# A change to a kernel

A Trainium2 kernel in Tile for eight cores. Each change is traced through the code before it is run; then its result is given, and at the end why.

## The reference

~~~python
import numpy as np
import jax
import jax.numpy as jnp
def _softmax(x, axis=-1):
    return jax.nn.softmax(x, axis=axis)
def _gelu(x):
    return jax.nn.gelu(x, approximate=True)
def _silu(x):
    return jax.nn.silu(x)
def _sigmoid(x):
    return jax.nn.sigmoid(x)
def _layernorm(x, axis=-1, eps=1e-05):
    m = jnp.mean(x, axis=axis, keepdims=True)
    v = jnp.var(x, axis=axis, keepdims=True)
    return (x - m) / jnp.sqrt(v + eps)
def _scatter_add(tgt, idx, src, axis=0):
    return tgt.at[idx].add(src)
def _segment_sum(src, seg, n):
    return jax.ops.segment_sum(src, seg, n)
kernel_name = 'mk_sandwich_d1_jaxref_r4_fad10a'
def setup_float32(seed: int=0):
    np.random.seed(seed)
    _w = jnp.asarray
    def _L0_attn_setup():
        import jax, jax.numpy as jnp
        import numpy as np
        N_EMBD = 256
        N_HEAD = 16
        HEAD_DIM = N_EMBD // N_HEAD
        LATENT_DIM = N_EMBD // 2
        B, T = (4, 512)
        key = jax.random.key(0)
        ks = jax.random.split(key, 5)
        def init(k, fan_in, fan_out):
            bound = 1.0 / np.sqrt(fan_in)
            return jax.random.uniform(k, (fan_in, fan_out), jnp.float32, -bound, bound)
        return {'x': jax.random.normal(ks[0], (B, T, N_EMBD), jnp.float32), 'Wc_down': init(ks[1], N_EMBD, LATENT_DIM), 'Wq_up': init(ks[2], LATENT_DIM, N_EMBD), 'Wkv_up': init(ks[3], LATENT_DIM, 2 * HEAD_DIM), 'Wc_proj': init(ks[4], N_EMBD, N_EMBD)}
    _L0_attn_in = _L0_attn_setup()
    def _L0_ffn_setup():
        import jax, jax.numpy as jnp
        import numpy as np
        E = 8
        D = 256
        F = 1024
        S, B = (512, 2)
        LN_EPS = 1e-05
        def _moe_forward(input_features, centroids, ln_g, ln_b, W1, b1, W2, b2):
            s, b, d = input_features.shape
            x = jnp.swapaxes(input_features, 0, 1).reshape(-1, d)
            logits = x.astype(jnp.float32) @ centroids.astype(jnp.float32).T
            assign = jnp.argmax(logits, axis=-1)
            onehot = jax.nn.one_hot(assign, E, dtype=x.dtype)
            disp = jnp.einsum('te,td->etd', onehot, x)
            mu = disp.mean(-1, keepdims=True)
            var = disp.var(-1, keepdims=True)
            xn = (disp - mu) * jax.lax.rsqrt(var + LN_EPS)
            xn = xn * ln_g[:, None, :] + ln_b[:, None, :]
            h = jax.nn.relu(jnp.einsum('etd,edf->etf', xn, W1) + b1[:, None, :])
            y = jnp.einsum('etf,efd->etd', h, W2) + b2[:, None, :]
            y = disp + y
            out = jnp.einsum('te,etd->td', onehot, y)
            return jnp.swapaxes(out.reshape(b, s, d), 0, 1)
        key = jax.random.key(0)
        ks = jax.random.split(key, 8)
        scale_in = 1.0 / np.sqrt(D)
        scale_ff = 1.0 / np.sqrt(F)
        return {'input_features': jax.random.normal(ks[0], (S, B, D), dtype=jnp.float32), 'centroids': jax.random.normal(ks[1], (E, D), dtype=jnp.float32) * scale_in, 'ln_g': jnp.ones((E, D), dtype=jnp.float32), 'ln_b': jnp.zeros((E, D), dtype=jnp.float32), 'W1': jax.random.normal(ks[2], (E, D, F), dtype=jnp.float32) * scale_in, 'b1': jax.random.normal(ks[3], (E, F), dtype=jnp.float32) * 0.01, 'W2': jax.random.normal(ks[4], (E, F, D), dtype=jnp.float32) * scale_ff, 'b2': jax.random.normal(ks[5], (E, D), dtype=jnp.float32) * 0.01}
    _L0_ffn_in = _L0_ffn_setup()
    _d = {'L0_attn_x': _L0_attn_in['x'], 'L0_attn_Wc_down': _L0_attn_in['Wc_down'], 'L0_attn_Wq_up': _L0_attn_in['Wq_up'], 'L0_attn_Wkv_up': _L0_attn_in['Wkv_up'], 'L0_attn_Wc_proj': _L0_attn_in['Wc_proj'], 'L0_ffn_centroids': _L0_ffn_in['centroids'], 'L0_ffn_ln_g': _L0_ffn_in['ln_g'], 'L0_ffn_ln_b': _L0_ffn_in['ln_b'], 'L0_ffn_W1': _L0_ffn_in['W1'], 'L0_ffn_b1': _L0_ffn_in['b1'], 'L0_ffn_W2': _L0_ffn_in['W2'], 'L0_ffn_b2': _L0_ffn_in['b2']}
    _x0 = _d['L0_attn_x']
    _d['L0_attn_x'] = jax.random.normal(jax.random.fold_in(jax.random.key(0), 1), (4, 1024, 256), dtype=_x0.dtype)
    del _x0
    return _d
def reference_float32(L0_attn_x, L0_attn_Wc_down, L0_attn_Wq_up, L0_attn_Wkv_up, L0_attn_Wc_proj, L0_ffn_centroids, L0_ffn_ln_g, L0_ffn_ln_b, L0_ffn_W1, L0_ffn_b1, L0_ffn_W2, L0_ffn_b2):
    def _L0_attn_ref(x, Wc_down, Wq_up, Wkv_up, Wc_proj):
        import jax, jax.numpy as jnp
        import numpy as np
        N_EMBD = 256
        N_HEAD = 16
        HEAD_DIM = N_EMBD // N_HEAD
        LATENT_DIM = N_EMBD // 2
        B, T = (4, 512)
        Bsz, Tlen, C = x.shape
        latent = x @ Wc_down
        q = (latent @ Wq_up).reshape(Bsz, Tlen, N_HEAD, HEAD_DIM)
        kv = latent @ Wkv_up
        k, v = (kv[..., :HEAD_DIM], kv[..., HEAD_DIM:])
        scale = 1.0 / np.sqrt(HEAD_DIM)
        att = jnp.einsum('bthd,bsd->bhts', q, k) * scale
        causal = jnp.tril(jnp.ones((Tlen, Tlen), dtype=bool))
        att = jnp.where(causal[None, None], att, -jnp.inf)
        att = jax.nn.softmax(att, axis=-1)
        y = jnp.einsum('bhts,bsd->bthd', att, v).reshape(Bsz, Tlen, C)
        return y @ Wc_proj
    def _L0_ffn_ref(input_features, centroids, ln_g, ln_b, W1, b1, W2, b2):
        import jax, jax.numpy as jnp
        import numpy as np
        E = 8
        D = 256
        F = 1024
        S, B = (512, 2)
        LN_EPS = 1e-05
        def _moe_forward(input_features, centroids, ln_g, ln_b, W1, b1, W2, b2):
            s, b, d = input_features.shape
            x = jnp.swapaxes(input_features, 0, 1).reshape(-1, d)
            logits = x.astype(jnp.float32) @ centroids.astype(jnp.float32).T
            assign = jnp.argmax(logits, axis=-1)
            onehot = jax.nn.one_hot(assign, E, dtype=x.dtype)
            disp = jnp.einsum('te,td->etd', onehot, x)
            mu = disp.mean(-1, keepdims=True)
            var = disp.var(-1, keepdims=True)
            xn = (disp - mu) * jax.lax.rsqrt(var + LN_EPS)
            xn = xn * ln_g[:, None, :] + ln_b[:, None, :]
            h = jax.nn.relu(jnp.einsum('etd,edf->etf', xn, W1) + b1[:, None, :])
            y = jnp.einsum('etf,efd->etd', h, W2) + b2[:, None, :]
            y = disp + y
            out = jnp.einsum('te,etd->td', onehot, y)
            return jnp.swapaxes(out.reshape(b, s, d), 0, 1)
        return _moe_forward(input_features, centroids, ln_g, ln_b, W1, b1, W2, b2)
    x = L0_attn_x
    x = x + _layernorm(_L0_attn_ref(_layernorm(x, axis=-1), L0_attn_Wc_down, L0_attn_Wq_up, L0_attn_Wkv_up, L0_attn_Wc_proj), axis=-1)
    x = x + _layernorm(_L0_ffn_ref(_layernorm(x, axis=-1), L0_ffn_centroids, L0_ffn_ln_g, L0_ffn_ln_b, L0_ffn_W1, L0_ffn_b1, L0_ffn_W2, L0_ffn_b2), axis=-1)
    return x
_drawn_inputs = setup_float32
def setup_float32(seed=0):
    import zlib
    import numpy as np
    out = dict(_drawn_inputs(seed))
    spreads = {'L0_ffn_ln_g': (1.0, 0.2), 'L0_ffn_ln_b': (0.0, 0.311)}
    factors = {'L0_ffn_b1': 22.597, 'L0_ffn_b2': 8.0}
    for name, (base, spread) in spreads.items():
        noise = np.random.default_rng([zlib.crc32(name.encode()), seed]).standard_normal(out[name].shape)
        drawn = base * np.exp(spread * noise) if base else spread * noise
        out[name] = jnp.asarray(drawn.astype(out[name].dtype))
    for name, factor in factors.items():
        out[name] = (out[name] * factor).astype(out[name].dtype)
    return out
def setup_inputs():
    return {k: jnp.asarray(v).astype(jnp.bfloat16) for k, v in setup_float32(0).items()}
def reference(**inputs):
    out = reference_float32(**{k: v.astype(jnp.float32) for k, v in inputs.items()})
    return jax.tree.map(lambda v: v.astype(jnp.bfloat16), out)
~~~

## The kernel

This version passes the check below. Parts that the changes do not touch are left out, as marked.

~~~python
import contextlib
import ml_dtypes
import numpy as np
from concourse import mybir
import concourse.bass as bass
from concourse.libnrt import ArmIdentity
from concourse.kernels.custom_comms.operand import get_peer_info
dt = mybir.dt
AF = mybir.ActivationFunctionType
ALU = mybir.AluOpType
ET = mybir.EngineType
AX = mybir.AxisListType
F32, F16, BF = dt.float32, dt.float16, dt.bfloat16
EPS = 1e-5
GROUPS = [[0, 1], [2, 3]]
CAP = 64
NOV = 3
RANGE2 = 256.0
HIGH = 100000
AHEAD = 2
def input_shard_spec():
    return {"L0_attn_x": (("core_a", "core_b"), None, None)}
def _tables():
    p = np.arange(128)
    ident = np.eye(128)
    upper = (p[:, None] < p[None, :]).astype(np.float64)
    ones = np.ones((128, 128))
    iota = np.tile(np.arange(896)[None], (128, 1))
# ... lines 29 to 37 left out
    const_d = np.tile((512 - 64 - 64 * np.arange(8))[None], (128, 1))
    t16 = np.concatenate([ident, upper, ones, iota, blocks, cols, const_d, p[:, None], perm, blocks2], 1).astype(np.float16)
    offs = {}
    o = 0
# ... lines 42 to 44 left out
    tok = np.array([2 * (i % 64) + i // 64 for i in range(128)])
    mask = np.stack([(tok[:, None] <= 2 * np.arange(64)[None] + a) for a in range(2)]).astype(np.float16) * np.float16(65504)
    col = np.arange(-768, 1024)
    tok2 = 128 * (col // 128) + tok[col % 128]
    mask2 = np.stack([np.where(tok2[None] <= 2 * p[:, None] + a, 0.0, -1e30) for a in range(2)]).astype(ml_dtypes.bfloat16)
    return t16, offs, mask, mask2
def kernel(tc, ins, outs):
# ... lines 52 to 58 left out
    with contextlib.ExitStack() as es:
        cst = es.enter_context(tc.tile_pool(name="cst", bufs=1))
        wk = es.enter_context(tc.tile_pool(name="wk", bufs=2))
        pp = es.enter_context(tc.tile_pool(name="pp", bufs=13))
        ps_s = es.enter_context(tc.tile_pool(name="ps_s", bufs=2, space=bass.MemoryType.PSUM))
        ps_v = es.enter_context(tc.tile_pool(name="ps_v", bufs=1, space=bass.MemoryType.PSUM))
        ps_w = es.enter_context(tc.tile_pool(name="ps_w", bufs=2, space=bass.MemoryType.PSUM))
        pro_es = contextlib.ExitStack()
        pro = pro_es.enter_context(tc.tile_pool(name="pro", bufs=1))
        def psum_v(dtype=F32):
            return ps_v.tile([128, 1024 if dtype == F32 else 2048], dtype, name="v", tag="v")
        PVs = [None, None]
        def psum_s():
            return ps_s.tile([128, 2, 512], F32, name="s", tag="s")
        def psum_w(dtype=F32):
            return ps_w.tile([128, 512 if dtype == F32 else 1024], dtype, name="w", tag="w")
        xt = pro.tile([128, 4, 2, 256], BF, name="xt")
        def load_x(j, eng):
            eng.dma_start(out=xt[:, j], in_=x[0, 256 * j:256 * j + 256, :].rearrange("(p s) d -> p s d", s=2))
        T16 = cst.tile([128, t16.shape[1]], F16, name="T16")
        wc = cst.tile([128, 2, 128], BF, name="wc")
        wq = cst.tile([128, 256], BF, name="wq")
        wkv = cst.tile([128, 32], BF, name="wkv")
# ... lines 82 to 92 left out
        mask = cst.tile([128, 64], F16, name="mask")
        xo = cst.tile([128, 4, 256], BF, name="xo")
        mask2 = pro.tile([128, 1792], BF, name="mask2")
        wp = cst.tile([128, 2, 256], BF, name="wp")
        cen = cst.tile([8, 256], BF, name="cen")
        lng = cst.tile([128, 256], BF, name="lng")
        lnb = cst.tile([128, 256], BF, name="lnb")
        b2 = cst.tile([128, 256], BF, name="b2")
        b1 = cst.tile([128, 1024], BF, name="b1")
        W1 = cst.tile([128, 8, 2, 1024], BF, name="W1")
        W2 = cst.tile([128, 8, 8, 256], BF, name="W2")
        mhalf = cst.tile([128, 8], F32, name="mhalf")
        nc.gpsimd.memset(mhalf[:], -0.5)
        eps = cst.tile([128, 2], F32, name="eps")
        nc.gpsimd.memset(eps[:, 0:1], EPS)
        nc.gpsimd.memset(eps[:, 1:2], EPS * EPS)
        wqp = cst.tile([128, 16, 32], BF, name="wqp")
        wkp = cst.tile([128, 4, 32], BF, name="wkp")
        v_sb = cst.tile([128, 8, 32], F16, name="v_sb")
        def zero(t):
            nc.gpsimd.memset(t.bitcast(dt.uint32), 0)
# ... lines 114 to 132 left out
        def tab(n, rows=128):
            o, w = offs[n]
            return T16[0:rows, o:o + w]
        ident, upper, ones = tab("ident"), tab("upper"), tab("ones")
        xn = pro.tile([128, 4, 2, 256], F16, name="xn")
        xnT = pro.tile([128, 2, 4, 256], F16, name="xnT")
        latT = pro.tile([128, 4, 256], F16, name="latT")
        kT = cst.tile([128, 1024], F16, name="kT")
        qT = cst.tile([128, 4, 512], F16, name="qT")
        kTz = cst.tile([128, 4, 1024], F16, name="kTz")
        sqk = pro.tile([32, 1024], BF, name="sqk")
        sqq = pro.tile([128, 4, 512], BF, name="sqq")
        mv1 = cst.tile([128, 4, 2, 2], F32, name="mv1")
        rs1 = cst.tile([128, 4, 2], F32, name="rs1")
        latv = latT[:].rearrange("l j t -> l (j t)").rearrange("l (b c) -> l b c", c=128)
        def rsqrt(dst, src, on_act):
            if on_act:
                nc.scalar.activation(dst, src, AF.Ln)
                nc.scalar.activation(dst, dst, AF.Exp, scale=-0.5)
            else:
                n = src.shape[-1]
                nc.gpsimd.tensor_tensor(out=dst, in0=src, in1=mhalf[:, 0:n], op=ALU.pow)
        def rsqrt_var(dst, var, on_act):
            if on_act:
                nc.scalar.activation(dst, var, AF.Ln, bias=eps[:, 0:1])
                nc.scalar.activation(dst, dst, AF.Exp, scale=-0.5)
            else:
                nc.vector.tensor_scalar(dst, var, EPS, None, op0=ALU.add)
                rsqrt(dst, dst, False)
        def copy(dst, src, on_act):
            if on_act:
                nc.scalar.copy(out=dst, in_=src)
            else:
                nc.vector.tensor_copy(out=dst, in_=src)
        def pro_stats(j, on_act):
            st = wk.tile([128, 2, 6], F32, name="st")
            for s in range(2):
                nc.vector.bn_stats(out=st[:, s], in_=xt[:, j, s])
            for s in range(2):
                nc.vector.bn_aggr(out=mv1[:, j, s], in_=st[:, s])
            nc.vector.tensor_scalar(rs1[:, j], mv1[:, j, :, 1], EPS, None, op0=ALU.add)
            rsqrt(rs1[:, j], rs1[:, j], on_act)
        def pro_norm(j):
            for s in range(2):
                nc.vector.tensor_scalar(xn[:, j, s], xt[:, j, s], mv1[:, j, s, 0:1], rs1[:, j, s:s + 1], op0=ALU.subtract, op1=ALU.mult)
        def pro_xT(j, act):
            pT = psum_w(F16)
            for k in range(2):
                for s in range(2):
                    nc.tensor.transpose(pT[:, (2 * k + s) * 128:(2 * k + s) * 128 + 128], xn[:, j, s, 128 * k:128 * k + 128], ident)
            for k in range(2):
                src = pT[:, 256 * k:256 * k + 256].rearrange("p (s h c) -> p h s c", s=2, h=2)
                dst = xnT[:, k, j].rearrange("p (h s c) -> p h s c", h=2, s=2)
                copy(dst, src, act and k == 0)
        def pro_lat(j, act):
            pl = psum_w()
            for k in range(2):
                nc.tensor.matmul(pl[:, 0:256], wc[:, k], xnT[:, k, j], start=(k == 0), stop=(k == 1))
            copy(latT[:, j], pl[:, 0:256], act)
        def pro_kv(j, act):
            pk = psum_w()
            nc.tensor.matmul(pk[:, 0:256], wkp[:].rearrange("p r c -> p (r c)"), latT[:, j], start=True, stop=True)
            for h in range(2):
                nc.tensor.matmul(pk[:, 256 + 16 * h:272 + 16 * h], latT[:, j, 128 * h:128 * h + 128], wkv[:, 16:32], start=True, stop=True)
            nc.vector.tensor_scalar(kT[:, 256 * j:256 * j + 256], pk[:, 0:256], kbias[:], None, op0=ALU.add)
            copy(v_sb[:, 2 * j:2 * j + 2, 1:17], pk[:, 256:288].rearrange("p (h c) -> p h c", h=2), act)
        def pro_q(jj, hg, act):
            pq = psum_w()
            for i in range(2):
                g = 2 * hg + i
                nc.tensor.matmul(pq[:, 256 * i:256 * i + 256], wqp[:, 4 * g:4 * g + 4].rearrange("p h c -> p (h c)"),
                                 latv[:, 4 * jj:4 * jj + 4, bass.ds(par * 64, 64)], start=True, stop=True)
            copy(qT[:, 2 * hg:2 * hg + 2, 256 * jj:256 * jj + 256], pq[:, 0:512].rearrange("p (g c) -> p g c", g=2), act)
        def padded_keys():
            zero(kTz[:].rearrange("p r t -> p (r t)"))
            for r in range(4):
                nc.gpsimd.tensor_copy(out=kTz[32 * r:32 * r + 32, r], in_=kT[32 * r:32 * r + 32])
        def squares_k():
            nc.vector.tensor_tensor(out=sqk[:], in0=kT[0:32], in1=kT[0:32], op=ALU.mult)
        def squares_q(jj):
            nc.vector.tensor_tensor(out=sqq[:, :, 256 * jj:256 * jj + 256], in0=qT[:, :, 256 * jj:256 * jj + 256], in1=qT[:, :, 256 * jj:256 * jj + 256], op=ALU.mult)
        def chunks(grp):
            q0, w = 128 * grp[0], 128 * len(grp)
            for kb in range(2 * grp[-1] + 2):
                c0 = max(q0, 64 * kb)
                n = q0 + w - c0
                gpc = 2 if n > 128 else 4
                for g0 in range(0, 4, gpc):
                    for rp in range(2):
                        yield kb, c0, n, gpc, g0, rp
        def score_exp(P, ch, padded=False):
            kb, c0, n, gpc, g0, rp = ch
# ... lines 225 to 236 left out
        def newP():
            return pp.tile([128, 2, 512], F16, name="P", tag="P")
        def diag_mask(P, ch):
            kb, c0, n, gpc, g0, rp = ch
            if c0 == 64 * kb:
                pview = P[:, :, 0:gpc * n].rearrange("p r (g c) -> p r g c", g=gpc)
                nc.vector.tensor_tensor(out=pview[:, :, :, 0:64], in0=pview[:, :, :, 0:64],
                                        in1=mask[:].unsqueeze(1).unsqueeze(1).to_broadcast([128, 2, gpc, 64]), op=ALU.min)
        def add_values(pair, grp):
            q0 = 128 * grp[0]
            kb, c0, n, gpc, g0, _ = pair[0][1]
            gi_ = GROUPS.index(grp)
            if PVs[gi_] is None:
                PVs[gi_] = psum_v()[:].rearrange("p (g c) -> p g c", g=4)
            PV = PVs[gi_]
            for gi in range(0, gpc, 2):
                g = g0 + gi
                for rp in range(2):
                    for ri in range(2):
                        r = 2 * rp + ri
                        nc.tensor.matmul(PV[32 * r:32 * r + 32, g:g + 2, c0 - q0:c0 - q0 + n], v_sb[:, kb],
                                         pair[rp][0][:, ri, gi * n:(gi + 2) * n].rearrange("p (g c) -> p g c", g=2),
                                         start=(kb == 0), stop=(kb == 2 * grp[-1] + 1), skip_group_check=True)
        cT = cst.tile([128, 2, 8], BF, name="cT")
        gT = cst.tile([128, 2, 8], F32, name="gT")
        bT = cst.tile([128, 2, 8], F32, name="bT")
        def small_tables():
            pc = psum_w(BF)
            for k in range(2):
                for i, src in enumerate((cen, lng, lnb)):
                    nc.tensor.transpose(pc[:, 16 * i + 8 * k:16 * i + 8 * k + 8], src[0:8, 128 * k:128 * k + 128], identb[:])
            for i, dst in enumerate((cT, gT, bT)):
                nc.vector.tensor_copy(out=dst[:], in_=pc[:, 16 * i:16 * i + 16].rearrange("p (k e) -> p k e", k=2))
        def pairs(grp):
            chs = list(chunks(grp))
            return [(chs[i], chs[i + 1]) for i in range(0, len(chs), 2)]
        for j in range(2):
            pro_stats(j, True)
        pro_norm(0)
        pro_norm(1)
        kbias = cst.tile([128, 1], F32, name="kbias")
        nc.vector.tensor_reduce(out=kbias[:], in_=ident.rearrange("p (r c) -> p r c", r=4)[:, :, 16:17].rearrange("p r c -> p (r c)"), axis=AX.X, op=ALU.add)
        sel32 = cst.tile([128, 1], F32, name="sel32")
        nc.vector.tensor_reduce(out=sel32[:], in_=ident.rearrange("p (r c) -> p r c", r=4)[:, :, 0:16], axis=AX.XY, op=ALU.add)
        sel = cst.tile([128, 1], BF, name="sel")
        nc.vector.tensor_copy(out=sel[:], in_=sel32[:])
        ident32 = cst.tile([128, 128], F32, name="ident32")
        nc.gpsimd.tensor_copy(out=ident32[:], in_=ident)
        identb = cst.tile([8, 8], BF, name="identb")
# ... lines 286 to 305 left out
        A, B = GROUPS
        pairsA, pairsB = pairs(A), pairs(B)
        def scored(pair, padded=False):
            res = []
            for ch in pair:
                P = newP()
                score_exp(P, ch, padded)
                diag_mask(P, ch)
                res.append((P, ch))
            return tuple(res)
        def attend(todo, grp):
            prev = None
            for pair in todo:
                cur = scored(pair)
                if prev:
                    add_values(prev, grp)
                prev = cur
            return prev
# ... lines 324 to 338 left out
        nm = wk.tile([128, 2], F32, name="nm")
# ... lines 340 to 344 left out
        nmr = wk.tile([1, 2], F32, name="nmr")
        nc.vector.tensor_reduce(out=nmr[:], in_=pnt[0:1, 0:256].rearrange("p (a b) -> p a b", a=2), axis=AX.X, op=ALU.max)
        safe = cst.tile([1, 1], dt.int32, name="safe")
        nc.vector.tensor_scalar(safe[:], nmr[:, 0:1], nmr[:, 1:2], RANGE2, op0=ALU.mult, op1=ALU.is_le)
        ok = nc.values_load(safe[0:1, 0:1], engines=[ET.PE, ET.Activation, ET.DVE, ET.Pool, ET.SP], min_val=0, max_val=1)
        with tc.If(ok == 0, preferred_fallthrough_block=False):
            nc.sync.dma_start(out=mask2[:], in_=d_mask2[bass.ds(par, 1)].rearrange("o p c -> (o p) c"))
            with tc.For_i(0, 4) as j:
                mrow = wk.tile([128, 4, 128], F16, name="mrow", bufs=1)
                nc.vector.memset(mrow[:], 0.0)
                mq = wk.tile([128, 4, 128], F16, name="mq", bufs=1)
                nc.vector.tensor_copy(out=mq[:], in_=qT[:, :, bass.ds(j * 128, 128)])
                mm = wk.tile([128, 1024], BF, name="mm", bufs=1)
# ... lines 358 to 377 left out
        late = es.enter_context(tc.tile_pool(name="late", bufs=1))
# ... lines 379 to 382 left out
        WxA = late.tile([128, NOV, 4, 1024], BF, name="Wx")
        c32 = cst.tile([128, 6], F32, name="c32")
        tail = [False]
        flip = [0]
        wn = [0]
        spare = []
        def evac(dst, src, relu=False, dve=False):
            flip[0] ^= 1
            if tail[0] and not dve:
                if relu:
                    nc.scalar.activation(dst, src, AF.Relu)
                else:
                    nc.scalar.copy(out=dst, in_=src)
            elif relu:
                nc.vector.tensor_scalar(dst, src, 0.0, None, op0=ALU.max)
            else:
                nc.vector.tensor_copy(out=dst, in_=src)
        def work():
            wn[0] += 1
            if tail[0] and wn[0] % 3:
                if not spare:
                    sa, sb = psum_s(), psum_s()
                    spare.extend([sa[:, 0], sb[:, 0], sa[:, 1], sb[:, 1]])
                return spare.pop(0)
            return psum_w()
        nsl = 512 + CAP * NOV
        ne = CAP * NOV
        V = [{}, {}]
        def front(gi_, grp):
            nt = len(grp)
            PV = PVs[gi_]
            small = psum_v if tail[0] else psum_w
            G = f"g{gi_}"
            if gi_:
                Wx = [[pp.tile([128, 1024], BF, name="P", tag="P") for _ in range(4)] for _ in range(NOV)]
            else:
                Wx = [[WxA[:, b, i] for i in range(4)] for b in range(NOV)]
            t_sb = cst.tile([128, nt, 256], F32, name="t_" + G)
            xln = cst.tile([128, nt, 256], F16, name="xln_" + G)
            xn4 = cst.tile([128, nt, 256], F16, name="xn4_" + G)
            OH = cst.tile([128, nt, 8], F16, name="OH_" + G)
            cc = cst.tile([128, nt], F32, name="cc_" + G)
            idx = cst.tile([128, nt], F32, name="idx_" + G)
            yu = wk.tile([128, 4, 256], F16, name="yu", bufs=1)
            for hb in range(2):
                if tail[0] and hb == 0:
                    nc.scalar.mul(out=yu[:, 0:2], in_=PV[:, 0:2], mul=1.0 / 256)
                else:
                    nc.vector.tensor_scalar(yu[:, 2 * hb:2 * hb + 2], PV[:, 2 * hb:2 * hb + 2], 1.0 / 256, None, op0=ALU.mult)
            yield
            pu = small(F16)
            for t in range(nt):
                for g in range(4):
                    nc.tensor.transpose(pu[:, 512 * t + 128 * g:512 * t + 128 * g + 128], yu[:, g, 128 * t:128 * t + 128], ident)
            puv = pu[:, 0:512 * nt].rearrange("p (t h c) -> p t h c", t=nt, c=32)
            rden = wk.tile([128, nt, 16], F32, name="rden", bufs=1)
            nc.vector.reciprocal(rden[:], puv[:, :, :, 0])
            y = wk.tile([128, nt, 16, 16], F16, name="y", bufs=1)
            nc.vector.tensor_tensor(out=y[:], in0=puv[:, :, :, 1:17], in1=rden[:].unsqueeze(3).to_broadcast([128, nt, 16, 16]), op=ALU.mult)
            yield
            yield
            py = small(F16)
            for t in range(nt):
                for k in range(2):
                    o = 128 * (2 * t + k)
                    nc.tensor.transpose(py[:, o:o + 128], y[:, t, 8 * k:8 * k + 8].rearrange("p h d -> p (h d)"), ident)
            yT = wk.tile([128, 2 * nt, 128], F16, name="yT", bufs=1)
            evac(yT[:], py[:, 0:256 * nt].rearrange("p (a c) -> p a c", c=128))
            yield
            pr = small()
            st2 = wk.tile([128, nt, 6], F32, name="st2")
            mv2 = wk.tile([128, nt, 2], F32, name="mv2")
            rs2 = wk.tile([128, nt], F32, name="rs2")
# ... lines 456 to 461 left out
            rsqrt_var(rs2[:], mv2[:, :, 1], True)
            yield
            yield
            st3 = wk.tile([128, nt, 6], F32, name="st3")
            mv3 = wk.tile([128, nt, 2], F32, name="mv3")
            rs3 = wk.tile([128, 2, nt], F32, name="rs3")
            for t, j in enumerate(grp):
                nc.vector.scalar_tensor_tensor(t_sb[:, t], pr[:, 256 * t:256 * t + 256], rs2[:, t:t + 1], xo[:, j], op0=ALU.mult, op1=ALU.add)
                nc.vector.bn_stats(out=st3[:, t], in_=t_sb[:, t])
# ... lines 471 to 475 left out
            nc.scalar.activation(rs3f, rs3f, AF.Exp, scale=-0.5)
            yield
            yield
            for t in range(nt):
                nc.vector.tensor_scalar(xln[:, t], t_sb[:, t], mv3[:, t, 0:1], rs3[:, 0, t:t + 1], op0=ALU.subtract, op1=ALU.mult)
            for t in range(nt):
                nc.gpsimd.tensor_scalar(xn4[:, t], t_sb[:, t], mv3[:, t, 0:1], rs3[:, 1, t:t + 1], op0=ALU.subtract, op1=ALU.mult)
            yield
            px = small(F16)
            for t in range(nt):
# ... lines 486 to 488 left out
            xT = wk.tile([128, 4, 128], F16, name="xT", bufs=1)
            evac(xT[:], px[:, 0:512].rearrange("p (a c) -> p a c", a=4))
            yield
            plg = small()
            for t in range(nt):
                for k in range(2):
                    nc.tensor.matmul(plg[:, 8 * t:8 * t + 8], xT[:, 2 * t + k], cT[:, k], start=(k == 0), stop=(k == 1))
            lg = wk.tile([128, nt, 8], F32, name="lg")
            nc.vector.tensor_copy(out=lg[:], in_=plg[:, 0:8 * nt].rearrange("p (t e) -> p t e", e=8))
            ix = wk.tile([128, nt, 8], dt.uint32, name="ix")
            mx = wk.tile([128, nt, 8], F32, name="mx")
# ... lines 500 to 504 left out
            for t in range(nt):
                nc.vector.tensor_scalar(OH[:, t], tab("iota")[:, 0:8], idx[:, t:t + 1], None, op0=ALU.is_equal)
            yield
            yield
            prk = small()
            for t in range(nt):
                for t2 in range(t):
                    nc.tensor.matmul(prk[:, 8 * t:8 * t + 8], ones, OH[:, t2], start=(t2 == 0), stop=False)
                nc.tensor.matmul(prk[:, 8 * t:8 * t + 8], upper, OH[:, t], start=(t == 0), stop=True)
            for t in range(nt):
                nc.tensor.matmul(prk[:, 8 * nt:8 * nt + 8], ones, OH[:, t], start=(t == 0), stop=(t == nt - 1))
            slot = cst.tile([128, nt], F32, name="slot_" + G)
            rk = wk.tile([128, 2, nt], F32, name="rk")
            tmp = wk.tile([128, nt, 8], F32, name="tmp")
            nc.vector.tensor_tensor(out=tmp[:], in0=OH[:], in1=prk[:, 0:8 * nt].rearrange("p (t e) -> p t e", e=8), op=ALU.mult)
            nc.vector.tensor_reduce(out=rk[:, 0], in_=tmp[:], axis=AX.X, op=ALU.add)
            slot1 = cst.tile([128, nt], F32, name="slot1_" + G)
            far = wk.tile([128, nt], F32, name="far")
            nc.vector.scalar_tensor_tensor(slot1[:], idx[:], float(CAP), rk[:, 0], op0=ALU.mult, op1=ALU.add)
            nc.vector.tensor_scalar(far[:], rk[:, 0], float(CAP), 4096.0, op0=ALU.is_ge, op1=ALU.mult)
            nc.vector.tensor_tensor(out=slot1[:], in0=slot1[:], in1=far[:], op=ALU.add)
            Pm = late.tile([128, nt, nsl], F16, name="Pm", bufs=2)
            for t in range(nt):
                nc.vector.tensor_scalar(Pm[:, t, 0:512], tab("iota")[:, 0:512], slot1[:, t:t + 1], None, op0=ALU.is_equal)
            cnt = wk.tile([128, 8], F32, name="cnt")
            nc.vector.tensor_copy(out=cnt[:], in_=prk[:, 8 * nt:8 * nt + 8])
            novf = wk.tile([128, 8], F32, name="novf")
            nc.vector.tensor_scalar(novf[:], cnt[:], float(CAP), None, op0=ALU.is_gt)
            for k in range(2, NOV + 1):
                nc.vector.scalar_tensor_tensor(novf[:], cnt[:], float(CAP * k), novf[:], op0=ALU.is_gt, op1=ALU.add)
            incl = wk.tile([128, 8], F32, name="incl")
            nc.vector.tensor_tensor_scan(incl[:], ones[:, 0:8], novf[:], 0.0, op0=ALU.mult, op1=ALU.add)
            exi = cst.tile([1, 8], dt.int32, name="exi_" + G)
            exc = wk.tile([128, NOV, 8], F32, name="exc")
            exf = cst.tile([128, NOV], F32, name="exf_" + G)
            nc.vector.tensor_tensor(out=exc[:], in0=incl[:].unsqueeze(1).to_broadcast([128, NOV, 8]),
                                    in1=tab("iota")[:, 0:NOV].unsqueeze(2).to_broadcast([128, NOV, 8]), op=ALU.is_le)
            nc.vector.tensor_reduce(out=exf[:], in_=exc[:], axis=AX.X, op=ALU.add)
            nc.vector.tensor_scalar(exf[:], exf[:], 7.0, None, op0=ALU.min)
            nc.vector.tensor_copy(out=exi[:, 0:NOV], in_=exf[0:1])
            nc.vector.tensor_copy(out=exi[:, NOV:NOV + 1], in_=incl[0:1, 7:8])
            for k in range(NOV):
                ex = nc.sync.value_load(exi[0:1, k:k + 1], min_val=0, max_val=7)
                for i in range(2):
                    nc.sync.dma_start(out=Wx[k][i][:, :], in_=ins["L0_ffn_W1"][bass.ds(ex, 1), 128 * i:128 * i + 128].rearrange("o p f -> p (o f)"))
                for i in range(2):
                    nc.sync.dma_start(out=Wx[k][2 + i][:, :].rearrange("p (k d) -> p k d", k=4),
                                      in_=ins["L0_ffn_W2"][bass.ds(ex, 1), 512 * i:512 * i + 512].rearrange("o (k p) d -> p (o k) d", p=128))
            V[gi_].update(locals())
            dd = wk.tile([128, 8], F32, name="dd")
            nc.vector.tensor_tensor(out=dd[:], in0=incl[:], in1=novf[:], op=ALU.subtract)
            nc.vector.scalar_tensor_tensor(dd[:], dd[:], float(CAP), tab("const_d"), op0=ALU.mult, op1=ALU.add)
            tmp2 = wk.tile([128, nt, 8], F32, name="tmp2")
            nc.vector.tensor_tensor(out=tmp2[:], in0=OH[:], in1=dd[:].unsqueeze(1).to_broadcast([128, nt, 8]), op=ALU.mult)
            nc.vector.tensor_reduce(out=rk[:, 1], in_=tmp2[:], axis=AX.X, op=ALU.add)
            nc.vector.scalar_tensor_tensor(slot[:], rk[:, 0], float(CAP), rk[:, 1], op0=ALU.is_ge, op1=ALU.mult)
            nc.vector.tensor_tensor(out=slot[:], in0=slot[:], in1=rk[:, 0], op=ALU.add)
            nc.vector.scalar_tensor_tensor(slot[:], idx[:], float(CAP), slot[:], op0=ALU.mult, op1=ALU.add)
            V[gi_].update(locals())
            yield
        def dispatch(gi_, grp):
            nt = len(grp)
            v = V[gi_]
            slot, exf, xn4, Pm = v["slot"], v["exf"], v["xn4"], v["Pm"]
            xs = late.tile([128, 2, 512], F16, name="xs")
            pv = psum_v() if tail[0] else None
            pds = [pv[:, 512 * k:512 * k + 512] if tail[0] else psum_w() for k in range(2)]
            for k in range(2):
                for t in range(nt):
                    nc.tensor.matmul(pds[k][:, 0:512], xn4[:, t, 128 * k:128 * k + 128], Pm[:, t, 0:512], start=(t == 0), stop=(t == nt - 1))
            for k in range(2):
                nc.vector.tensor_tensor(out=xs[:, k, 0:512].rearrange("p (e c) -> p e c", e=8), in0=pds[k][:, 0:512].rearrange("p (e c) -> p e c", e=8),
                                        in1=gT[:, k].unsqueeze(2).to_broadcast([128, 8, 64]), op=ALU.mult)
                nc.vector.tensor_tensor(out=xs[:, k, 0:512], in0=xs[:, k, 0:512], in1=bx[:, k], op=ALU.add)
                yield
            for t in range(nt):
                nc.vector.tensor_scalar(Pm[:, t, 512:nsl], tab("iota")[:, 512:nsl], slot[:, t:t + 1], None, op0=ALU.is_equal)
            oho = late.tile([128, NOV, CAP], F16, name="oho", bufs=2)
            nc.vector.tensor_tensor(out=oho[:], in0=exf[:].unsqueeze(2).to_broadcast([128, NOV, CAP]),
                                    in1=tab("pcol").unsqueeze(1).to_broadcast([128, NOV, CAP]), op=ALU.is_equal)
            ohf = oho[:].rearrange("p k c -> p (k c)")
            V[gi_].update(locals())
        def begin(gi_):
            V[gi_]["hT"] = late.tile([128, 8, 512], F16, name="hT")
            V[gi_]["ysb"] = late.tile([128, 6, 256], F16, name="ysb", bufs=2)
        nbT = late.tile([128, 4, 8], F32, name="nbT")
        bsel = late.tile([128, 4, 8, 32], BF, name="bsel")
        b2p = late.tile([128, 256], F16, name="b2p")
        def fold_b1():
            zero(bsel[:].rearrange("p f e c -> p (f e c)"))
            pb = psum_w(BF)
            for i in range(4):
                nc.tensor.transpose(pb[:, 8 * i:8 * i + 8], b1[0:8, 256 * i:256 * i + 128], identb[:])
            pbv = pb[:, 0:32].rearrange("p (f e) -> p f e", e=8)
            nc.vector.tensor_scalar(nbT[:], pbv, -1.0, None, op0=ALU.mult)
            for g in range(2):
                nc.vector.tensor_copy(out=bsel[:, :, 4 * g:4 * g + 4, g], in_=pbv[:, :, 4 * g:4 * g + 4])
            p2 = psum_w()
            nc.tensor.matmul(p2[:, 0:256], tab("perm"), b2[:], start=True, stop=False, skip_group_check=True)
            for i in range(4):
                for g in range(2):
                    for c in range(4):
                        nc.tensor.matmul(p2[32 * c:32 * c + 32, 0:256], bsel[:, i, c + 4 * g], W2[:, c + 4 * g, 2 * i],
                                         start=False, stop=(i == 3 and g == 1), skip_group_check=True)
            nc.vector.tensor_copy(out=b2p[:], in_=p2[:, 0:256])
        def fixed(gi_, grp):
            v = V[gi_]
            xs, hT, ysb = v["xs"], v["hT"], v["ysb"]
            for f in range(8):
                ph = work()
                if f % 2:
                    nc.tensor.matmul(ph[:, 0:512], b1[:, 128 * f:128 * f + 128], tab("blocks"), start=True, stop=False, skip_group_check=True)
                for e in range(8):
                    for k in range(2):
                        nc.tensor.matmul(ph[:, 64 * e:64 * e + 64], W1[:, e, k, 128 * f:128 * f + 128], xs[:, k, 64 * e:64 * e + 64],
                                         start=(f % 2 == 0 and e == 0 and k == 0), stop=(k == 1), skip_group_check=True)
                if f % 2:
                    nc.scalar.activation(hT[:, f, 0:512], ph[:, 0:512], AF.Relu)
                else:
                    nc.vector.tensor_tensor(out=hT[:, f, 0:512].rearrange("p (e c) -> p e c", e=8), in0=ph[:, 0:512].rearrange("p (e c) -> p e c", e=8),
                                            in1=nbT[:, f // 2].unsqueeze(2).to_broadcast([128, 8, 64]), op=ALU.max)
                yield
            for ep in range(4):
                py2 = work()
                for i in range(2):
                    o = 64 * (2 * ep + i)
                    nc.tensor.matmul(py2[64 * i:64 * i + 64, 0:256], tab("blocks2")[:, o:o + 64], b2p[:], start=True, stop=False, skip_group_check=True)
                for f in range(8):
                    for i in range(2):
                        e = 2 * ep + i
                        nc.tensor.matmul(py2[64 * i:64 * i + 64, 0:256], hT[:, f, 64 * e:64 * e + 64], W2[:, e, f], start=False, stop=(f == 7), skip_group_check=True)
                evac(ysb[:, ep], py2[:, 0:256])
                yield ep
        def extra(gi_, grp, b0, nb, dve=False):
            v = V[gi_]
            nt = len(grp)
            ysb, xn4, Pm, Wx = (v[k] for k in ("ysb", "xn4", "Pm", "Wx"))
            ohb = v["ohf"][:, 64 * b0:64 * (b0 + nb)]
            n = 64 * nb
            xsx = wk.tile([128, 2, 128], F16, name="xsx", bufs=1)
            hTx = wk.tile([128, 8, 128], F16, name="hTx", bufs=1)
            s0 = 512 + 64 * b0
            pg = work()
            for i, src in enumerate((lng, lnb)):
                for k in range(2):
                    nc.tensor.matmul(pg[:, n * (2 * i + k):n * (2 * i + k + 1)], src[:, 128 * k:128 * k + 128], ohb, start=True, stop=True)
            gx = wk.tile([128, 2, 2, 128], F32, name="gx", bufs=1)
            evac(gx[:, :, :, 0:n], pg[:, 0:4 * n].rearrange("p (i k c) -> p i k c", i=2, k=2), dve=dve)
            pd = work()
            for k in range(2):
                for t in range(nt):
                    nc.tensor.matmul(pd[:, n * k:n * k + n], xn4[:, t, 128 * k:128 * k + 128], Pm[:, t, s0:s0 + n], start=(t == 0), stop=(t == nt - 1))
            xe = wk.tile([128, 2, 128], F32, name="xe", bufs=1)
            nc.vector.tensor_tensor(out=xe[:, :, 0:n], in0=pd[:, 0:2 * n].rearrange("p (k c) -> p k c", k=2), in1=gx[:, 0, :, 0:n], op=ALU.mult)
            nc.vector.tensor_tensor(out=xsx[:, :, 0:n], in0=xe[:, :, 0:n], in1=gx[:, 1, :, 0:n], op=ALU.add)
            yield
            nf = 8 // nb
            for f0 in range(0, 8, nf):
                ph = work()
                for f in range(f0, f0 + nf):
                    o = n * (f - f0)
                    nc.tensor.matmul(ph[:, o:o + n], b1[:, 128 * f:128 * f + 128], ohb, start=(f == f0), stop=False, skip_group_check=True)
                    for b in range(nb):
                        for k in range(2):
                            nc.tensor.matmul(ph[:, o + 64 * b:o + 64 * b + 64], Wx[b0 + b][k][:, 128 * f:128 * f + 128], xsx[:, k, 64 * b:64 * b + 64],
                                             start=False, stop=(k == 1), skip_group_check=True)
                evac(hTx[:, f0:f0 + nf, 0:n], ph[:, 0:512].rearrange("p (f c) -> p f c", f=nf), relu=True, dve=dve)
            yield
            py2 = work()
            for i in range(nb):
                nc.tensor.matmul(py2[64 * i:64 * i + 64, 0:256], ohb[:, 64 * i:64 * i + 64], b2[:], start=True, stop=False, skip_group_check=True)
            for f in range(8):
                for i in range(nb):
                    o = 64 * (f % 2 if nb == 1 else i)
                    nc.tensor.matmul(py2[o:o + 64, 0:256], hTx[:, f, 64 * i:64 * i + 64], Wx[b0 + i][2 + f // 4][:, 256 * (f % 4):256 * (f % 4) + 256],
                                     start=(nb == 1 and f == 1), stop=(f >= 6), skip_group_check=True)
            evac(ysb[:, 4 + min(b0, 1)], py2[:, 0:256], dve=dve)
            yield
        def unsort(gi_, grp):
            nt = len(grp)
            v = V[gi_]
            slot = v["slot"]
            psl = work()
            for t in range(nt):
                dg = wk.tile([128, 128], F16, name="dg")
                nc.gpsimd.tensor_scalar(dg[:], ident, slot[:, t:t + 1], None, op0=ALU.mult)
                nc.tensor.matmul(psl[:, 128 * t:128 * t + 128], ones, dg[:], start=True, stop=True)
            srow = late.tile([128, 128 * nt], F16, name="srow", bufs=2)
            evac(srow[:], psl[:, 0:128 * nt])
            PT = late.tile([128, 6, 128 * nt], F16, name="PT", bufs=2)
            for s in range(6):
                nc.gpsimd.tensor_scalar(PT[:, s], srow[:], c32[:, s:s + 1], None, op0=ALU.is_equal)
            yield
            V[gi_].update(locals())
        def back(gi_, grp, parts):
            v = V[gi_]
            PT, ysb, xln = v["PT"], v["ysb"], v["xln"]
            if -1 in parts:
                v["pm"] = psum_v()
            for t in range(len(grp)):
                dst = v["pm"][:, 512 * t:512 * t + 256]
                for s in parts:
                    if s < 0:
                        nc.tensor.matmul(dst, ident, xln[:, t], start=True, stop=False, skip_group_check=True)
                    else:
                                nc.tensor.matmul(dst, PT[:, s, 128 * t:128 * t + 128], ysb[:, s], start=False, stop=(s in (3, 5)), skip_group_check=True)
        def finish(gi_, grp):
            nt = len(grp)
            G = f"g{gi_}"
            v = V[gi_]
            cc, t_sb, pm = v["cc"], v["t_sb"], v["pm"]
            og = cst.tile([128, nt, 256], BF, name="og_" + G)
            mv4 = wk.tile([128, nt, 2], F32, name="mv4")
            rs4 = wk.tile([128, nt], F32, name="rs4")
            st4 = wk.tile([128, nt, 6], F32, name="st4")
            nm4 = wk.tile([128, 1], F32, name="nm4")
            for t in range(nt):
                nc.gpsimd.tensor_scalar(t_sb[:, t], t_sb[:, t], cc[:, t:t + 1], None, op0=ALU.subtract)
            for t in range(nt):
                nc.vector.bn_stats(out=st4[:, t], in_=pm[:, 512 * t:512 * t + 256])
# ... lines 725 to 727 left out
            w4 = wk.tile([128, nt, 256], F32, name="w4", bufs=1)
            nc.vector.tensor_scalar(w4[:, 0], pm[:, 0:256], mv4[:, 0, 0:1], rs4[:, 0:1], op0=ALU.subtract, op1=ALU.mult)
            nc.scalar.activation(w4[:, 1], pm[:, 512:768], AF.Identity, scale=rs4[:, 1:2], bias=nm4[:])
            for t in range(nt):
                nc.vector.tensor_tensor(out=og[:, t], in0=w4[:, t], in1=t_sb[:, t], op=ALU.add)
            yield
            every = evs[gi_]
            with tc.collective(replica_groups=[list(range(8))], shared_outs=[every], sems=1, alternate_barrier_sems=True) as col:
# ... lines 736 to 738 left out
                    root = by_logical[arm.logical - r]
                    if r != 0:
                        pi = get_peer_info(arm.pa, root.pa)
                        col.remote_dma(every[:, r].rearrange("p t d -> p (t d)"), og[:].rearrange("p t d -> p (t d)"), remote_sem=recv, pid=pi.peer_pid, routing_id=pi.peer_routing_id, dma_engine_mask=pi.peer_dma_mask)
                    else:
                        col.wait_entry_barrier(synchronizes=[every])
                        tot = sum(bin(get_peer_info(by_logical[arm.logical + k].pa, root.pa).peer_dma_mask).count("1") for k in range(1, 8))
                        col.wait_inc(recv, tot, acquire=[every])
            ov = out.rearrange("b (j p s) d -> p b s j d", j=4, s=2)
            oeng = nc.scalar if gi_ else nc.sync
            for t, j in enumerate(grp):
                oeng.dma_start(out=ov[:, 0, 0, j], in_=og[:, t])
            for r in range(1, 8):
                (oeng if r % 2 else nc.sync).dma_start(out=ov[:, r // 2, r % 2, grp[0]:grp[-1] + 1], in_=every[:, r])
        every_ = kTz[:].rearrange("p r t -> p (r t)").bitcast(BF).rearrange("p (r t d) -> p r t d", r=8, d=256)
        evs = [every_, every_]
        nc.vector.tensor_copy(out=c32[:], in_=tab("cols"))
        bx = late.tile([128, 2, 512], F16, name="bx")
        nc.gpsimd.tensor_copy(out=bx[:].rearrange("p k (e c) -> p k e c", e=8), in_=bT[:].unsqueeze(3).to_broadcast([128, 2, 8, 64]))
        fA = front(0, A)
        with tc.high_priority(offset=HIGH):
            next(fA)
        with tc.high_priority(offset=HIGH):
            for pair in pairsB[AHEAD:]:
                with tc.manual_schedule(engines={ET.PE}):
                    ahead.append(scored(pair, True))
                    add_values(ahead.pop(0), B)
                for _ in range(1):
                    next(fA, None)
            with tc.manual_schedule(engines={ET.PE}):
                while ahead:
                    add_values(ahead.pop(0), B)
        def run(*gens):
            for g in gens:
                for _ in g:
                    pass
        with tc.high_priority(offset=HIGH):
            run(fA)
        with tc.high_priority(offset=HIGH // 2):
            run(dispatch(0, A))
        fold_b1()
        tail[0] = True
        def nov(gi_):
            return nc.values_load(V[gi_]["exi"][0:1, NOV:NOV + 1], engines=[ET.PE, ET.DVE], min_val=0, max_val=NOV)
        novA = nov(0)
        begin(0)
        run(unsort(0, A))
        fix, ex = fixed(0, A), extra(0, A, 0, 1)
        for i, _ in enumerate(fix):
            if i in (5, 7, 9):
                next(ex, None)
        run(ex)
        with tc.high_priority(offset=HIGH):
            run(front(1, B))
        begin(1)
        with tc.high_priority(offset=HIGH // 2):
            run(dispatch(1, B))
        back(0, A, (-1, 4, 0, 1, 2, 3))
        run(unsort(1, B))
        fix, ex = fixed(1, B), extra(1, B, 0, 1)
        for _ in range(8):
            next(fix)
        novB = nov(1)
        spare.clear()
        with tc.If(novA > 1, preferred_fallthrough_block=False):
            run(extra(0, A, 1, 2, dve=True))
            back(0, A, (5,))
        spare.clear()
        with tc.high_priority(offset=HIGH // 4):
            run(finish(0, A))
        with tc.manual_schedule(engines={ET.PE}):
            next(ex)
            next(fix)
            next(ex)
            next(fix)
            run(ex)
            next(fix)
            back(1, B, (-1, 0, 4, 1))
            run(fix)
            back(1, B, (2, 3))
        spare.clear()
        with tc.If(novB > 1, preferred_fallthrough_block=False):
            run(extra(1, B, 1, 2, dve=True))
            back(1, B, (5,))
        spare.clear()
        run(finish(1, B))
~~~

## The check

Each version is built for the chip and then run in the instruction-level simulator with its race detector on. The run must end, and the outputs must be finite and agree with the reference within bounds. A version can fail by a data race, a semaphore race, a deadlock, NaN or inf, wrong values, a read of memory that it has not written, or a refusal by the build. The simulator fills memory that was never written with NaN and refuses most reads of bytes that still belong to an earlier tile. Tile gives a tile its slot at its first write; tiles of one tag take their slots in the order in which the code first writes them, while other ready work may be reordered; a deadlock over slots is found when the kernel is built. The race detector takes semaphore waits and drains, with what follows from them, as order. Queue order serves between TensorE's matmuls and transposes, except in the row-tile case below; on another engine it does not order a compute instruction's write after an earlier compute instruction's read, whatever the distance. It also counts as data races, when nothing orders them, two engines on one PSUM bank and 32-partition quadrant, reads included; two matmuls from different row tiles of one tiling mode into one bank and quadrant; and two Pool instructions in which different Q7 cores both read or both write the same 16 partitions, the cores being counted from each operand's start partition. A wait on an engine's compute instruction covers its earlier compute instructions. Most reads of SBUF or PSUM bytes last written under another tensor's name are refused, padding included.

## Change 1, to the kernel above

~~~diff
--- before.py
+++ after.py
@@ -425,7 +425,7 @@
             idx = cst.tile([128, nt], F32, name="idx_" + G)
             yu = wk.tile([128, 4, 256], F16, name="yu", bufs=1)
             for hb in range(2):
-                if tail[0] and hb == 0:
+                if tail[0]:
                     nc.scalar.mul(out=yu[:, 0:2], in_=PV[:, 0:2], mul=1.0 / 256)
                 else:
                     nc.vector.tensor_scalar(yu[:, 2 * hb:2 * hb + 2], PV[:, 2 * hb:2 * hb + 2], 1.0 / 256, None, op0=ALU.mult)
@@ -526,6 +526,8 @@
             Pm = late.tile([128, nt, nsl], F16, name="Pm", bufs=2)
             for t in range(nt):
                 nc.vector.tensor_scalar(Pm[:, t, 0:512], tab("iota")[:, 0:512], slot1[:, t:t + 1], None, op0=ALU.is_equal)
+            V[gi_].update(locals())
+            yield
             cnt = wk.tile([128, 8], F32, name="cnt")
             nc.vector.tensor_copy(out=cnt[:], in_=prk[:, 8 * nt:8 * nt + 8])
             novf = wk.tile([128, 8], F32, name="novf")
@@ -562,10 +564,10 @@
             nc.vector.scalar_tensor_tensor(slot[:], idx[:], float(CAP), slot[:], op0=ALU.mult, op1=ALU.add)
             V[gi_].update(locals())
             yield
-        def dispatch(gi_, grp):
+        def sort_in(gi_, grp):
             nt = len(grp)
             v = V[gi_]
-            slot, exf, xn4, Pm = v["slot"], v["exf"], v["xn4"], v["Pm"]
+            xn4, Pm = v["xn4"], v["Pm"]
             xs = late.tile([128, 2, 512], F16, name="xs")
             pv = psum_v() if tail[0] else None
             pds = [pv[:, 512 * k:512 * k + 512] if tail[0] else psum_w() for k in range(2)]
@@ -577,13 +579,19 @@
                                         in1=gT[:, k].unsqueeze(2).to_broadcast([128, 8, 64]), op=ALU.mult)
                 nc.vector.tensor_tensor(out=xs[:, k, 0:512], in0=xs[:, k, 0:512], in1=bx[:, k], op=ALU.add)
                 yield
+            v["xs"] = xs
+        def dispatch(gi_, grp):
+            nt = len(grp)
+            v = V[gi_]
+            slot, exf, Pm = v["slot"], v["exf"], v["Pm"]
             for t in range(nt):
                 nc.vector.tensor_scalar(Pm[:, t, 512:nsl], tab("iota")[:, 512:nsl], slot[:, t:t + 1], None, op0=ALU.is_equal)
             oho = late.tile([128, NOV, CAP], F16, name="oho", bufs=2)
             nc.vector.tensor_tensor(out=oho[:], in0=exf[:].unsqueeze(2).to_broadcast([128, NOV, CAP]),
                                     in1=tab("pcol").unsqueeze(1).to_broadcast([128, NOV, CAP]), op=ALU.is_equal)
             ohf = oho[:].rearrange("p k c -> p (k c)")
-            V[gi_].update(locals())
+            v["ohf"] = ohf
+            yield
         def begin(gi_):
             V[gi_]["hT"] = late.tile([128, 8, 512], F16, name="hT")
             V[gi_]["ysb"] = late.tile([128, 6, 256], F16, name="ysb", bufs=2)
@@ -758,13 +766,16 @@
         fA = front(0, A)
         with tc.high_priority(offset=HIGH):
             next(fA)
+        FRONT = 13
+        npre = 0
         with tc.high_priority(offset=HIGH):
             for pair in pairsB[AHEAD:]:
                 with tc.manual_schedule(engines={ET.PE}):
                     ahead.append(scored(pair, True))
                     add_values(ahead.pop(0), B)
-                for _ in range(1):
-                    next(fA, None)
+                if npre < FRONT:
+                    next(fA)
+                    npre += 1
             with tc.manual_schedule(engines={ET.PE}):
                 while ahead:
                     add_values(ahead.pop(0), B)
@@ -773,9 +784,11 @@
                 for _ in g:
                     pass
         with tc.high_priority(offset=HIGH):
-            run(fA)
+            for _ in range(FRONT - npre):
+                next(fA)
         with tc.high_priority(offset=HIGH // 2):
-            run(dispatch(0, A))
+            run(sort_in(0, A))
+            run(fA, dispatch(0, A))
         fold_b1()
         tail[0] = True
         def nov(gi_):
@@ -788,11 +801,14 @@
             if i in (5, 7, 9):
                 next(ex, None)
         run(ex)
+        begin(1)
         with tc.high_priority(offset=HIGH):
-            run(front(1, B))
-        begin(1)
+            fB = front(1, B)
+            for _ in range(FRONT + 1):
+                next(fB)
+            run(sort_in(1, B))
         with tc.high_priority(offset=HIGH // 2):
-            run(dispatch(1, B))
+            run(fB, dispatch(1, B))
         back(0, A, (-1, 4, 0, 1, 2, 3))
         run(unsort(1, B))
         fix, ex = fixed(1, B), extra(1, B, 0, 1)
~~~

### Trace

1. The diff, hunk by hunk.
   - Hunk 1 (`front`): the condition becomes `if tail[0]:`. Tile `yu` (pool `wk`, `bufs=1`) and `PV` (pool `ps_v`).
   - Hunk 2 (`front`): `V[gi_].update(locals())` and a `yield` after `Pm[:, t, 0:512]`, before `cnt` reads `prk`.
   - Hunks 3 and 4: `dispatch` splits into `sort_in` (`xs`, `pds`, `gT`, `bx`) and `dispatch` (`Pm[:, t, 512:nsl]`, `oho`). `v["xs"]` and `v["ohf"]` replace the update by locals.
   - Hunk 5: `FRONT = 13`, with counted steps of `fA` in the `pairsB` loop.
   - Hunk 6: the remaining steps of `fA`, then `sort_in(0, A)`, then `run(fA, dispatch(0, A))`.
   - Hunk 7: `begin(1)` moves ahead of `front(1, B)`; 14 steps of `fB`, `sort_in(1, B)`, then the rest.

2. Hunk 1 for group A. `tail = [False]` stands until `tail[0] = True`, which follows `fold_b1()`. The first `next(fA)` runs before that, so both trips take the `else` branch. Trip hb=0 writes `yu[:, 0:2]` from `PV[:, 0:2]`, and trip hb=1 writes `yu[:, 2:4]` from `PV[:, 2:4]`. Shape [128, 4, 256] is fully written, so group A is unchanged by this hunk.

3. Hunk 1 for group B. `front(1, B)` is stepped after `tail[0] = True`, and no printed line sets it back. Before the change, hb=0 used ScalarE on planes 0 and 1, and hb=1 fell to the vector line on planes 2 and 3.
   - After the change, both trips run `nc.scalar.mul(out=yu[:, 0:2], in_=PV[:, 0:2], mul=1.0 / 256)`.
   - The indices in that line are literal and do not use `hb`. Trip 0 writes planes 0 and 1; trip 1 writes planes 0 and 1 again with the same values. Nobody in group B writes `yu[:, 2:4]`.
   - The two equal writes are on one engine, and a repeated write is a dependency that Tile tracks, so they raise no race.

4. Does anything read `yu[:, 2:4]`? The next lines are `for t in range(nt): for g in range(4):` with `nc.tensor.transpose(pu[...], yu[:, g, 128 * t:128 * t + 128], ident)`.
   - For t=0, g=0 and g=1 read written planes. g=2 reads `yu[:, 2, 0:128]` and g=3 reads `yu[:, 3, 0:128]`. For t=1 the same planes are read at columns 128 to 255.
   - Four of the eight transposes read 2 planes x 256 columns x 2 bytes = 1024 bytes per partition that this tile has not written.

5. What do those bytes hold? `yu` comes from `wk.tile(..., name="yu", bufs=1)`, one slot for its tag. Group A's `yu` filled that slot; group B's `yu` takes it at its first write, the ScalarE multiply into planes 0 and 1.
   - Planes 2 and 3 therefore still belong to group A's tile. The check refuses a read of bytes that still belong to an earlier tile, so the run stops there rather than ending with finite wrong values.
   - The shape is the same in both groups (`[128, 4, 256]`), so the offsets match.
   - No conditional guards this: `front(1, B)` is traced unconditionally, so every schedule meets the read.

6. Hunk 2 and the step counts. Visible yields in `front`: 1 after `yu`, 2 and 3 after `y`, 4 after `yT`, 5 and 6 after `rsqrt_var`, 7 and 8 after the `rs3f` exponential, 9 after `xn4`, 10 after `xT`, 11 and 12 after `OH`, 13 the new one, 14 at the end.
   - Group A receives 1 + 13 = 14 steps, and group B receives 14. With the visible yields, both reach the last one, and `run(fA, ...)` then ends the generator.
   - A yield in the left-out parts would make the new one the 14th. Either way at least 14 yields exist, so no `next` raises StopIteration, and `Pm` and `xn4` are in `V` when `sort_in` runs.

7. Is there a slot cycle if the stop falls at the new yield? In group B `prk` is `psum_v()` and `sort_in` takes another `psum_v()` from a one-buffer pool, while `cnt` and its read of `prk` are traced later.
   - The matmul into `pds` must wait for the release of `prk`, which needs `cnt`. `cnt` depends on `prk` alone, not on `xs`, and nothing printed pins VectorE to code order there, so it is ready work that may go ahead.
   - In group A, `prk` is one of two `psum_w` slots, and `pds` asks for two. The same argument applies: `cnt` can free the slot first. With 14 visible yields, the question does not even arise, because `cnt` is traced first. No cycle is shown, though the left-out lines leave a small doubt.

8. Names after the split. `fixed` needs `xs`, `hT`, `ysb`; `sort_in` sets `xs` and `begin` sets the other two. `extra` needs `ysb`, `xn4`, `Pm`, `Wx`, `ohf`: `front` supplies `xn4`, `Pm` and `Wx`, and `dispatch` sets `ohf`.
   - Later calls of `V[gi_].update(locals())` in `front` hold no `xs`, `hT` or `ysb` of their own, so they overwrite nothing.
   - `dispatch` writes `Pm[:, t, 512:nsl]` from `slot`, whose last write comes before the final yield, and `run(fB, dispatch(1, B))` exhausts `fB` first. The body of `dispatch` starts only when iterated, so its lookups see the completed dictionary. This closes.

9. Hunk 7. `begin(1)` only calls `tile()`; slots go at the first write, so moving it allocates nothing earlier. `xs` of group B is first written after `fixed(0, A)` has traced its reads of group A's `xs`, so that one slot passes in code order. The new operands of `sort_in` are the old ones, legal for their engines.

10. Forecast. The certain fault is in steps 3 to 5: group B's planes 2 and 3 of `yu` are read by the transposes with no write under that tile, over bytes of group A's tile. It precedes any use of group B's values. The slot question of step 7 is possible only with left-out yields, and ready work resolves it. The expected failure is a refused read of another tile's bytes.

Verdict before the run: it reads memory that it has not written, or goes out of bounds (chance of passing: 2 in 100).

### Result

The version gave wrong values.

~~~text
AssertionError: relative error 4.839098e-01 > 2e-2
assert 0.48390976507554 < 0.02
~~~

## Trying a fix

Steps 3 and 4 found it: group B leaves `yu[:, 2:4]` unwritten. The message's 0.48390976507554 against 0.02 fits stale planes transposed, likely group A's bytes. Repair must index ScalarE's planes by `hb`, keeping both halves there.

~~~diff
--- before.py
+++ after.py
@@ -427,5 +427,5 @@
             for hb in range(2):
                 if tail[0]:
-                    nc.scalar.mul(out=yu[:, 0:2], in_=PV[:, 0:2], mul=1.0 / 256)
+                    nc.scalar.mul(out=yu[:, 2 * hb:2 * hb + 2], in_=PV[:, 2 * hb:2 * hb + 2], mul=1.0 / 256)
                 else:
                     nc.vector.tensor_scalar(yu[:, 2 * hb:2 * hb + 2], PV[:, 2 * hb:2 * hb + 2], 1.0 / 256, None, op0=ALU.mult)
~~~

The two ScalarE trips now write planes 0 to 1 and 2 to 3, so all eight transposes of group B read its own values. No tile, slot or byte is added, and both PSUM reads stay on one engine. The remaining risk is a second fault in the split of `dispatch` or the step counts, hidden by the first; the names all close and the build already succeeded, so it weighs little. Chance of passing: 92 in 100.

The patched version passed the check.

The run confirms that writing all four planes of `yu` removes the wrong values; the patched version was not run on a chip. The patch cures the fault, adds no order, and keeps both evacuations on ScalarE. The bytes behind the wrong values were not shown. By the visible yields, `FRONT = 13` still traces `sort_in` after the last yield of `front`, past the new one; this is left unmended.

## Why change 1 failed

In group B both trips write `yu[:, 0:2]`, and the transposes read planes 2 and 3, which nothing has written. The check's own rule decides only how this shows: it refuses most reads of bytes last written under another tensor's name. That this read was spared is inferred from the value assertion. Before the change, `and hb == 0` sent the second trip to the vector line, which wrote planes 2 and 3. A chip, not run, would be harmed too, since by the code no instruction supplies those planes.

The trace in hindsight. Step 5 went wrong: "The check refuses a read of bytes that still belong to an earlier tile, so the run stops there rather than ending with finite wrong values." It applied the refusal as if it held for every read, while the check refuses most reads. The narrower rule, "most reads", would have left room for stale finite values. Step 10 repeated the error.

Steps 2 to 4 hold, and so do the 14 visible yields of step 6. The doubt of step 7 did not come true: the patched version was built and passed. By the visible yields, 14 steps take `front` past the new yield, so `cnt` is traced before `sort_in`.

To carry over. When a condition inside a loop is widened, check that the newly shared branch uses the loop index for every slice. If a slice is left unwritten, remember that most reads of it are refused, not all, before choosing between a refused read and stale values.
